# SBUF reuse and wider overlap in the fused graph-attention layernorm: five weight slots, a double-buffered turned block, aliased x and adjacency staging, and mask reloads from the scalar queue

A Trainium2 kernel in raw Bass, reviewed for correctness before it was run.

## The reference

~~~python
import numpy as np
import jax
import jax.numpy as jnp
def _softmax(x, axis=-1):
    return jax.nn.softmax(x, axis=axis)
def _gelu(x):
    return jax.nn.gelu(x, approximate=True)
def _silu(x):
    return jax.nn.silu(x)
def _sigmoid(x):
    return jax.nn.sigmoid(x)
def _layernorm(x, axis=-1, eps=1e-05):
    m = jnp.mean(x, axis=axis, keepdims=True)
    v = jnp.var(x, axis=axis, keepdims=True)
    return (x - m) / jnp.sqrt(v + eps)
def _scatter_add(tgt, idx, src, axis=0):
    return tgt.at[idx].add(src)
def _segment_sum(src, seg, n):
    return jax.ops.segment_sum(src, seg, n)
kernel_name = 'mk_adj_resnorm_d1_adj_r2_cd0312'
def setup_inputs(seed: int=0):
    np.random.seed(seed)
    _w = jnp.asarray
    def _rec_inputs():
        import jax
        import jax.numpy as jnp
        _gk = jax.random.key(seed)
        x = -0.000929 + 1 * jax.random.normal(jax.random.fold_in(_gk, 1), (2048, 256), jnp.float32)
        _a = jax.random.bernoulli(jax.random.fold_in(_gk, 2), 0.00390625, (2048, 2048))
        _af = _a.astype(jnp.float32)
        _af = _af * jax.random.uniform(jax.random.fold_in(_gk, 3), (2048, 2048), jnp.float32, 0.05, 5.22011)
        adj = _af
        return (x, adj)
    x, adj = _rec_inputs()
    def _L0_gnn_setup():
        import jax, jax.numpy as jnp
        import numpy as np
        N = 1024
        HID = 256
        H = 8
        key = jax.random.key(seed)
        ks = jax.random.split(key, 8)
        x = jax.random.normal(ks[0], (N, HID), dtype=jnp.float32)
        sp = jax.random.normal(ks[1], (N, N), dtype=jnp.float32)
        zero_mask = jax.random.uniform(ks[2], (N, N)) < 0.2
        spatial_encoding = jnp.where(zero_mask, 0.0, sp)
        edge_encoding = jax.random.normal(ks[3], (N, N), dtype=jnp.float32)
        s = 1.0 / np.sqrt(HID)
        Wq = jax.random.normal(ks[4], (HID, HID * H), dtype=jnp.float32) * s
        Wk = jax.random.normal(ks[5], (HID, HID * H), dtype=jnp.float32) * s
        Wv = jax.random.normal(ks[6], (HID, HID * H), dtype=jnp.float32) * s
        Wout = jax.random.normal(ks[7], (HID * H, HID), dtype=jnp.float32) * (1.0 / np.sqrt(HID * H))
        return {'x': x, 'spatial_encoding': spatial_encoding, 'edge_encoding': edge_encoding, 'Wq': Wq, 'Wk': Wk, 'Wv': Wv, 'Wout': Wout}
    _L0_gnn_all = _L0_gnn_setup()
    _L0_gnn_in = {k: v for k, v in _L0_gnn_all.items() if k in ('Wq', 'Wk', 'Wv', 'Wout')}
    del _L0_gnn_all
    return {'x': x, 'adj': adj, 'L0_gnn_Wq': _L0_gnn_in['Wq'], 'L0_gnn_Wk': _L0_gnn_in['Wk'], 'L0_gnn_Wv': _L0_gnn_in['Wv'], 'L0_gnn_Wout': _L0_gnn_in['Wout']}
def reference(x, adj, L0_gnn_Wq, L0_gnn_Wk, L0_gnn_Wv, L0_gnn_Wout):
    import jax
    import jax.numpy as jnp
    def _L0_gnn_ref(x, spatial_encoding, edge_encoding, Wq, Wk, Wv, Wout):
        import jax, jax.numpy as jnp
        import numpy as np
        N = 1024
        HID = 256
        H = 8
        n, d = x.shape
        h = Wq.shape[1] // d
        scale = d ** (-0.5)
        q = (x @ Wq).reshape(h, n, d)
        k = (x @ Wk).reshape(h, n, d)
        v = (x @ Wv).reshape(h, n, d)
        a = jnp.einsum('hnd,hmd->hnm', q, k) * scale
        a = a + spatial_encoding + edge_encoding
        mask = spatial_encoding == 0.0
        a = jnp.where(mask, -1000000.0, a)
        a = jax.nn.softmax(a, axis=-1)
        a = jnp.where(mask, 0.0, a)
        out = jnp.einsum('hnm,hmd->hnd', a, v)
        out = out.transpose(1, 0, 2).reshape(n, h * d)
        return out @ Wout
    x = _layernorm(x + _L0_gnn_ref(x, adj, adj, L0_gnn_Wq, L0_gnn_Wk, L0_gnn_Wv, L0_gnn_Wout), axis=-1)
    return x
_drawn_inputs = setup_inputs
def setup_inputs(seed=0):
    import zlib
    import numpy as np
    out = dict(_drawn_inputs(seed))
    spreads = {}
    factors = {}
    for name, (base, spread) in spreads.items():
        noise = np.random.default_rng([zlib.crc32(name.encode()), seed]).standard_normal(out[name].shape)
        drawn = base * np.exp(spread * noise) if base else spread * noise
        out[name] = jnp.asarray(drawn.astype(out[name].dtype))
    for name, factor in factors.items():
        out[name] = (out[name] * factor).astype(out[name].dtype)
    return out
~~~

## The kernel before

This version passed the check below.

~~~python
from contextlib import ExitStack
import concourse.bass as bass
from concourse import mybir
F32 = mybir.dt.float32
F32R = mybir.dt.float32r
U8 = mybir.dt.uint8
ALU = mybir.AluOpType
ACT = mybir.ActivationFunctionType
AX_X = mybir.AxisListType.X
P = 128
BANK = 512
HI, LO = 0, 1
BIG = 2.0 ** 100
FLOOR = -1.0e6
NO_FLOOR = -(2.0 ** 120)
LOWEST = -3.0e38
EPS = 1e-5
QUAD, QUADS = 32, 4
LAG = 3
RING = 6
SLOTS = 6
def graph_attention_layernorm(nc, x, adj, wq, wk, wv, wout, out):
    N, D = x.shape
    H = wq.shape[1] // D
    C = N // (N // H)
    R = N // H
    KC = D // P
    HALVES = R // P
    TILES = C * HALVES
    BANKS = N // BANK
    TPB = BANK // P
    CHUNKS = N // P
    ALL = H * TILES
    SCALE = float(D) ** -0.5
    assert C == H and KC == 2 and HALVES == 2 and BANKS == 4 and BANK == KC * R and TILES == 16
    with ExitStack() as ctx:
        def sem(name):
            return ctx.enter_context(nc.semaphore(name))
        def sbuf(name, shape, dt=F32, where=ctx):
            return where.enter_context(nc.sbuf_tensor(name, shape, dt))
        m_dram = nc.dram_tensor("m_dram", [TILES, P, N], F32, kind="Internal").ap()
        y_acc = sbuf("y_acc", [P, TILES, D])
        ident = sbuf("ident", [P, P])
        k_split = sbuf("k_split", [P, 2, KC, N], F32R)
        v_split = sbuf("v_split", [P, CHUNKS, 2, D], F32R)
        q_split = [sbuf(f"q_split{i}", [P, 2, KC, R], F32R) for i in range(2)]
        vt_split = [sbuf(f"vt_split{i}", [P, 2, KC, R], F32R) for i in range(2)]
        before = ExitStack()
        raw_places = []
        for i in range(SLOTS + 1):
            sbuf(f"high_place{i}", [P, KC, D], where=before)
            raw_places.append(sbuf(f"raw_w{i}", [P, KC, D], where=before))
        raw_slot, raw_wout = raw_places[:SLOTS], raw_places[SLOTS]
        before.close()
        w_slot = [sbuf(f"w_slot{i}", [P, 2, KC, D], F32R) for i in range(SLOTS)]
        w_out = sbuf("w_out", [P, 2, KC, D], F32R)
        x_t = sbuf("x_t", [P, 2, KC, R], F32R)
        raw_x = sbuf("raw_x", [P, HALVES, D])
        m_sb = [sbuf(f"m_sb{i}", [P, N]) for i in range(2)]
        t_p = sbuf("t_p", [P, N])
        blocks = sbuf("blocks", [P, N])
        p_turned = sbuf("p_turned", [P, N])
        p_split = [sbuf(f"p_split{i}", [P, 2, N], F32R) for i in range(2)]
        adj_chunk = [sbuf(f"adj_chunk{i}", [P, BANK]) for i in range(2)]
        zero_mark = sbuf("zero_mark", [P, BANK], U8)
        small = sbuf("small", [P, 180])
        taken = [0]
        def part_of_small(n):
            taken[0] += n
            return small[:, taken[0] - n:taken[0]]
        maxima = part_of_small(TILES * (BANKS + 1)).rearrange("p (t b) -> p t b", t=TILES)
        neg_max, row_sum, floor_exp, rdenom, count, no_mask = (part_of_small(TILES) for _ in range(6))
        chunk_count = part_of_small(BANKS)
        ln = adj_chunk[0]
        bn = ln[:, 0:6]
        mean_var = ln[:, 8:8 + 2 * TILES].rearrange("p (t s) -> p t s", s=2)
        var_eps, std, rstd, newton, inv = (ln[:, 64 + i * TILES:64 + (i + 1) * TILES] for i in range(5))
        y_bank = [ctx.enter_context(nc.psum_tensor(f"y_bank{i}", [P, BANK], F32)) for i in range(2)]
        bank = [ctx.enter_context(nc.psum_tensor(f"bank{i}", [P, BANK], F32)) for i in range(RING)]
        ident_filled, ident_ready = sem("ident_filled"), sem("ident_ready")
        x_loaded = sem("x_loaded")
        w_loaded = [sem(f"w_loaded{i}") for i in range(SLOTS)]
        w_hi, w_lo = sem("w_hi"), sem("w_lo")
        wout_loaded, wout_hi, wout_lo = sem("wout_loaded"), sem("wout_hi"), sem("wout_lo")
        y_init = sem("y_init")
        projected, proj_hi = sem("projected"), sem("proj_hi")
        scores_done = sem("scores_done")
        emptied = [sem(f"emptied{i}") for i in range(RING)]
        max_ready, exp_done, floor_done = sem("max_ready"), sem("exp_done"), sem("floor_done")
        turned = sem("turned")
        shuffled = [sem(f"shuffled{i}") for i in range(QUADS)]
        p_hi, p_lo = sem("p_hi"), sem("p_lo")
        denom_ready, rdenom_ready = sem("denom_ready"), sem("rdenom_ready")
        y_done, y_half, y_added = sem("y_done"), sem("y_half"), sem("y_added")
        adj_loaded = [sem(f"adj_loaded{i}") for i in range(2)]
        marked, m_chunk, counted, floor_part, floors = (sem("marked"), sem("m_chunk"), sem("counted"),
                                                        sem("floor_part"), sem("floors"))
        m_stored = sem("m_stored")
        m_loaded = [sem(f"m_loaded{i}") for i in range(2)]
        bn_ready, mv_ready, ln_var, ln_std = sem("bn_ready"), sem("mv_ready"), sem("ln_var"), sem("ln_std")
        ln_step, normed, stored = sem("ln_step"), sem("normed"), sem("stored")
        adj_rows = adj.rearrange("(f p c) j -> c f p j", f=HALVES, c=C)
        x_tokens = x.rearrange("(f p c) e -> f p c e", f=HALVES, c=C)
        out_tokens = out.rearrange("(f p c) e -> f p c e", f=HALVES, c=C)
        y_tokens = y_acc[:].rearrange("p (c f) e -> p f c e", f=HALVES)
        TERMS = [(a, b, k) for k in range(KC) for a, b in ((HI, HI), (HI, LO), (LO, HI))]
        home, nth, fills = {}, {}, [0] * RING
        def give_home(key):
            r = len(home) % RING
            fills[r] += 1
            home[key] = (r, fills[r])
            if key[0] != "s":
                nth[key] = len(nth)
        w_order = {}
        def in_order(key):
            give_home(key)
            if key[0] in ("k", "q", "vt"):
                w_order[key] = len(w_order)
        VALUES_FROM = LAG
        LAST_Q = 2 * (C - 2)
        TURN_X = LAST_Q + 1
        in_order(("x", 0))
        for tau in range(ALL):
            h, t = divmod(tau, TILES)
            if t == 0:
                for c in range(C):
                    in_order(("k", h, c))
                in_order(("q", h, 0))
            if t == VALUES_FROM:
                for c in range(C + 1):
                    if c < C:
                        in_order(("vt", h, c))
                    if c:
                        in_order(("v", h, c - 1))
            for b in range(BANKS):
                in_order(("s", tau, b))
                if b == 1 and t % 2 == 0 and t <= LAST_Q:
                    in_order(("q", h, t // 2 + 1))
                if b == 1 and t == TURN_X and h + 1 < H:
                    in_order(("x", h + 1))
        w_keys = list(w_order)
        def q_slot(h, c):
            return q_split[(h * C + c) % 2]
        def halves(bank_ap):
            return bank_ap[:].rearrange("p (o r) -> p o r", o=2)
        def place_of(key, part):
            kind, h = key[0], key[1]
            if kind == "x":
                return x_t[:, part]
            if kind == "k":
                return k_split[:, part, :, key[2] * R:(key[2] + 1) * R]
            if kind == "q":
                return q_slot(h, key[2])[:, part]
            if kind == "vt":
                return vt_split[key[2] % 2][:, part]
            return v_split[:, key[2] * HALVES:(key[2] + 1) * HALVES, part, :]
        def w_of(key):
            return w_slot[w_order[key] % SLOTS]
        def rows_of(w, h):
            return w[h * R:(h + 1) * R, :].rearrange("(a p) e -> p a e", p=P)
        def quad(i):
            return slice(i * QUAD, (i + 1) * QUAD)
        def by_chunk(ap):
            return ap.rearrange("p (j i b) -> p j i b", i=QUADS, b=QUAD)
        with nc.Block() as block:
            @block.sync
            def _(sp):
                src = {"k": wk, "q": wq, "vt": wv}
                def load_x(h):
                    if h:
                        sp.wait_ge(projected, nth["x", h - 1] + 1)
                    sp.dma_start(raw_x[:], rows_of(x, h)).then_inc(x_loaded, 16)
                loaded = [0]
                def load_w(upto):
                    while loaded[0] < min(upto, len(w_keys)):
                        n = loaded[0]
                        loaded[0] = n + 1
                        key = w_keys[n]
                        if n >= SLOTS:
                            sp.wait_ge(projected, nth[w_keys[n - SLOTS]] + 1)
                        columns = src[key[0]].rearrange("(k p) n -> p k n", p=P)[:, :, key[2] * D:(key[2] + 1) * D]
                        sp.dma_start(raw_slot[n % SLOTS][:], columns).then_inc(w_loaded[n % SLOTS], 16)
                def load_w_behind(*key):
                    load_w(w_order[key] + SLOTS + 1)
                def load_wout(h):
                    if h:
                        sp.wait_ge(projected, nth["v", h - 1, C - 1] + 1)
                    sp.dma_start(raw_wout[:], rows_of(wout, h)).then_inc(wout_loaded, 16)
                def load_adj(a):
                    if a >= TILES * BANKS:
                        return
                    t, q = divmod(a, BANKS)
                    if a >= 2:
                        sp.wait_ge(m_chunk, a - 1)
                    sp.dma_start(adj_chunk[a % 2][:], adj_rows[t // 2, t % 2][:, q * BANK:(q + 1) * BANK]
                                 ).then_inc(adj_loaded[a % 2], 16)
                def store_m(t):
                    sp.wait_ge(m_chunk, (t + 1) * BANKS)
                    if t:
                        sp.wait_ge(m_stored, 16 * t)
                    sp.dma_start(m_dram[t], m_sb[t % 2][:]).then_inc(m_stored, 16)
                def load_m(tau):
                    sp.wait_ge(max_ready, tau - 1)
                    if tau == TILES:
                        sp.wait_ge(m_stored, 16 * TILES)
                    sp.dma_start(m_sb[tau % 2][:], m_dram[tau % TILES]).then_inc(m_loaded[tau % 2], 16)
                def shuffle(tau, i):
                    if i == 0:
                        sp.wait_ge(turned, tau + 1)
                    if tau:
                        sp.wait_ge(p_lo, 4 * (tau - 1) + i + 1)
                    for j in range(QUADS):
                        sp.dma_start(p_turned[quad(j), i * BANK:(i + 1) * BANK],
                                     blocks[quad(i), j * BANK:(j + 1) * BANK]).then_inc(shuffled[i], 16)
                load_x(0)
                load_w(2)
                load_adj(0)
                load_w(3)
                load_adj(1)
                load_w(SLOTS)
                for a in range(2, BANKS):
                    load_w_behind("k", 0, a - 2)
                    load_adj(a)
                for c in range(2, 6):
                    load_w_behind("k", 0, c)
                load_wout(0)
                for tau in range(ALL + 1):
                    h, t = divmod(tau, TILES)
                    if h == 0:
                        store_m(t)
                        if t == 1:
                            for f in range(HALVES):
                                sp.dma_start(y_tokens[:, f], x_tokens[f]).then_inc(y_init, 16)
                    if TILES <= tau + 1 < ALL:
                        load_m(tau + 1)
                    opens, sums = tau < ALL and t == 0, t == VALUES_FROM
                    if opens:
                        if h:
                            load_wout(h)
                        load_w_behind("k", h, 2)
                    if sums:
                        load_w_behind("vt", h, 1)
                    for i in range(QUADS):
                        if tau:
                            shuffle(tau - 1, i)
                        if h == 0 and t + 1 < TILES:
                            load_adj((t + 1) * BANKS + i)
                        if opens:
                            load_w_behind("k", h, 3 + i)
                        if sums:
                            load_w_behind("vt", h, 2 + i)
                    if opens:
                        load_w_behind("q", h, 0)
                    if sums:
                        load_w_behind("vt", h, C - 1)
                    if tau < ALL and t % 2 == 0 and t <= LAST_Q:
                        load_w_behind("q", h, t // 2 + 1)
                    if t == 1 and h + 1 < H:
                        load_x(h + 1)
                assert loaded[0] == len(w_keys)
                def store_out(first, stop):
                    for f in range(HALVES):
                        sp.dma_start(out_tokens[f][:, first:stop], y_tokens[:, f, first:stop]).then_inc(stored, 16)
                sp.wait_ge(normed, 8)
                store_out(0, 4)
                sp.wait_ge(normed, TILES - 2)
                store_out(4, C - 1)
                for f in range(HALVES):
                    sp.wait_ge(normed, TILES - 1 + f)
                    sp.dma_start(out_tokens[f][:, C - 1], y_tokens[:, f, C - 1]).then_inc(stored, 16)
                sp.wait_ge(stored, 16 * 3 * HALVES)
            @block.tensor
            def _(pe):
                def own(key):
                    r, fill = home[key]
                    if fill > 1:
                        pe.wait_ge(emptied[r], fill - 1)
                    return bank[r]
                def wait_emptied(key):
                    r, fill = home[key]
                    pe.wait_ge(emptied[r], fill)
                def project(key, left, right):
                    dst = own(key)
                    for o in range(2):
                        for i, (a, b, k) in enumerate(TERMS):
                            mm = nc.tensor.matmul(dst[:, o * R:(o + 1) * R], left[:, a, k, o * P:(o + 1) * P],
                                                  right[:, b, k, :], start=(i == 0), stop=(i == len(TERMS) - 1))
                    mm.then_inc(projected, 1)
                def project_x(key):
                    pe.wait_ge(w_lo, w_order[key] + 1)
                    project(key, w_of(key), x_t)
                def turn_x(h):
                    dst = own(("x", h))
                    pe.wait_ge(x_loaded, 16 * (h + 1))
                    for kc in range(KC):
                        for f in range(HALVES):
                            mm = nc.tensor.transpose(dst[:, kc * R + f * P:kc * R + (f + 1) * P],
                                                     raw_x[:, f, kc * P:(kc + 1) * P], ident[:])
                    mm.then_inc(projected, 1)
                def scores(tau, b):
                    h, t = divmod(tau, TILES)
                    f = t % 2
                    dst = own(("s", tau, b))
                    q = q_slot(h, t // 2)
                    if b == 0 and f == 0:
                        wait_emptied(("q", h, t // 2))
                    if t == 0:
                        wait_emptied(("k", h, 2 * b))
                        wait_emptied(("k", h, 2 * b + 1))
                    for i, (a, kk, k) in enumerate(TERMS):
                        mm = nc.tensor.matmul(dst[:], q[:, a, k, f * P:(f + 1) * P],
                                              k_split[:, kk, k, b * BANK:(b + 1) * BANK],
                                              start=(i == 0), stop=(i == len(TERMS) - 1))
                    mm.then_inc(scores_done, 1)
                def values(tau, g):
                    h, t = divmod(tau, TILES)
                    y = y_bank[tau % 2]
                    if g == 0:
                        pe.wait_ge(p_lo, 4 * (tau + 1))
                        if tau >= 2:
                            pe.wait_ge(y_added, tau - 1)
                    if t == 0:
                        wait_emptied(("v", h, 2 * g))
                        wait_emptied(("v", h, 2 * g + 1))
                    for j in range(TPB * g, TPB * (g + 1)):
                        hi, lo = (p_split[tau % 2][:, part, j * P:(j + 1) * P] for part in (HI, LO))
                        first, last = j == 0, j == CHUNKS - 1
                        if first:
                            nc.tensor.matmul(y[:], hi, v_split[:, j].rearrange("p s d -> p (s d)"),
                                             start=True, stop=False)
                        nc.tensor.matmul(y[:, 0:D], lo, v_split[:, j, HI], start=False, stop=False)
                        if not first:
                            mm = nc.tensor.matmul(y[:], hi, v_split[:, j].rearrange("p s d -> p (s d)"),
                                                  start=False, stop=last)
                    if g == BANKS - 1:
                        mm.then_inc(y_done, 1)
                pe.wait_ge(ident_ready, 1)
                turn_x(0)
                wait_emptied(("x", 0))
                for tau in range(ALL + LAG):
                    h, t = divmod(tau, TILES)
                    if tau < ALL and t == 0:
                        if h:
                            wait_emptied(("x", h))
                        for c in range(C):
                            project_x(("k", h, c))
                        project_x(("q", h, 0))
                    if tau < ALL and t == VALUES_FROM:
                        pe.wait_ge(wout_lo, h + 1)
                        for c in range(C + 1):
                            if c < C:
                                project_x(("vt", h, c))
                            if c:
                                wait_emptied(("vt", h, c - 1))
                                project(("v", h, c - 1), vt_split[(c - 1) % 2], w_out)
                    for g in range(BANKS):
                        if tau < ALL:
                            scores(tau, g)
                            if g == 1 and t % 2 == 0 and t <= LAST_Q:
                                project_x(("q", h, t // 2 + 1))
                            if g == 1 and t == TURN_X and h + 1 < H:
                                turn_x(h + 1)
                        if tau >= LAG:
                            values(tau - LAG, g)
            @block.gpsimd
            def _(pool):
                nc.gpsimd.memset(t_p[:, 0:P], 1.0).then_inc(ident_filled, 1)
                pool.wait_ge(ident_filled, 1)
                nc.gpsimd.affine_select(out=ident[:], in_=t_p[:, 0:P], compare_op=ALU.is_equal, fill=0.0, base=0,
                                        pattern=[[-1, P]], channel_multiplier=1).then_inc(ident_ready, 1)
                split = [0]
                def lo_w(upto):
                    while split[0] < min(upto, len(w_keys)):
                        n = split[0]
                        split[0] = n + 1
                        w = w_slot[n % SLOTS]
                        pool.wait_ge(w_hi, n + 1)
                        nc.gpsimd.tensor_tensor(w[:, LO], raw_slot[n % SLOTS][:], w[:, HI].bitcast(F32),
                                                ALU.subtract).then_inc(w_lo, 1)
                def lo_wout(h):
                    pool.wait_ge(wout_hi, h + 1)
                    nc.gpsimd.tensor_tensor(w_out[:, LO], raw_wout[:], w_out[:, HI].bitcast(F32),
                                            ALU.subtract).then_inc(wout_lo, 1)
                def lo_p(tau, i):
                    hi, lo = (by_chunk(p_split[tau % 2][:, part])[:, :, i, :] for part in (HI, LO))
                    pool.wait_ge(p_hi, 4 * tau + i + 1)
                    nc.gpsimd.tensor_tensor(lo, p_turned[:, i * BANK:(i + 1) * BANK].rearrange(
                        "p (j b) -> p j b", b=QUAD), hi.bitcast(F32), ALU.subtract).then_inc(p_lo, 1)
                lo_w(3)
                for tau in range(ALL + LAG):
                    h, t = divmod(tau, TILES)
                    if tau < ALL and t == 0:
                        for c in range(C):
                            lo_w(w_order["k", h, c] + 4)
                            if c % 2 == 1 and tau:
                                lo_p(tau - 2, c // 2)
                        lo_w(w_order["q", h, 0] + 4)
                        lo_wout(h)
                    if tau < ALL and t == VALUES_FROM:
                        for c in range(C):
                            lo_w(w_order["vt", h, c] + 4)
                            if c % 2 == 1:
                                lo_p(tau - 2, c // 2)
                    for i in range(QUADS):
                        if 2 <= tau < ALL + 2 and not (tau < ALL and t in (0, VALUES_FROM)):
                            lo_p(tau - 2, i)
                    if tau < ALL and t % 2 == 0 and t <= LAST_Q:
                        lo_w(w_order["q", h, t // 2 + 1] + 5)
            @block.scalar
            def _(act):
                split = [0]
                def hi_w(upto):
                    while split[0] < min(upto, len(w_keys)):
                        n = split[0]
                        split[0] = n + 1
                        w = w_slot[n % SLOTS]
                        act.wait_ge(w_loaded[n % SLOTS], 16 * (n // SLOTS + 1))
                        nc.scalar.activation(w[:, HI], raw_slot[n % SLOTS][:], ACT.Copy).then_inc(w_hi, 1)
                def hi_wout(h):
                    act.wait_ge(wout_loaded, 16 * (h + 1))
                    nc.scalar.activation(w_out[:, HI], raw_wout[:], ACT.Copy).then_inc(wout_hi, 1)
                def hi_of(key):
                    act.wait_ge(projected, nth[key] + 1)
                    nc.scalar.activation(place_of(key, HI), halves(bank[home[key][0]]), ACT.Copy,
                                         scale=SCALE / 2 if key[0] == "q" else 1.0).then_inc(proj_hi, 1)
                def exp_tile(tau):
                    t = tau % TILES
                    act.wait_ge(max_ready, tau + 1)
                    nc.scalar.activation(t_p[:], t_p[:], ACT.Exp, bias=neg_max[:, t:t + 1], scale=1.0,
                                         accum_out=row_sum[:, t:t + 1]).then_inc(exp_done, 1)
                    nc.scalar.activation(floor_exp[:, t:t + 1], maxima[:, t, BANKS:BANKS + 1], ACT.Exp,
                                         bias=neg_max[:, t:t + 1], scale=1.0).then_inc(floor_done, 1)
                def hi_p(tau, i):
                    if i == 0 and tau >= 2:
                        act.wait_ge(y_done, tau - 1)
                    act.wait_ge(shuffled[i], 64 * (tau + 1))
                    nc.scalar.activation(by_chunk(p_split[tau % 2][:, HI])[:, :, i, :],
                                         p_turned[:, i * BANK:(i + 1) * BANK].rearrange("p (j b) -> p j b", b=QUAD),
                                         ACT.Copy).then_inc(p_hi, 1)
                def sqrt_of(part, tiles):
                    act.wait_ge(ln_var, part + 1)
                    nc.scalar.activation(std[:, tiles], var_eps[:, tiles], ACT.Sqrt).then_inc(ln_std, 1)
                hi_of(("x", 0))
                hi_w(3)
                for tau in range(ALL + LAG):
                    h, t = divmod(tau, TILES)
                    if 1 <= tau <= ALL:
                        exp_tile(tau - 1)
                    if tau < ALL and t == 0:
                        for c in range(C):
                            hi_of(("k", h, c))
                            hi_w(w_order["k", h, c] + 4)
                            if c % 2 == 1 and tau:
                                hi_p(tau - 2, c // 2)
                        hi_of(("q", h, 0))
                        hi_w(w_order["q", h, 0] + 4)
                        hi_wout(h)
                    if tau < ALL and t == VALUES_FROM:
                        for c in range(C + 1):
                            if c < C:
                                hi_of(("vt", h, c))
                                hi_w(w_order["vt", h, c] + 4)
                            if c:
                                hi_of(("v", h, c - 1))
                            if c % 2 == 1:
                                hi_p(tau - 2, c // 2)
                    for i in range(QUADS):
                        if 2 <= tau < ALL + 2 and not (tau < ALL and t in (0, VALUES_FROM)):
                            hi_p(tau - 2, i)
                    if tau < ALL and t % 2 == 0 and t <= LAST_Q:
                        hi_of(("q", h, t // 2 + 1))
                        hi_w(w_order["q", h, t // 2 + 1] + 5)
                    if t == TURN_X and h + 1 < H:
                        hi_of(("x", h + 1))
                sqrt_of(0, slice(0, TILES - 1))
                sqrt_of(1, slice(TILES - 1, TILES))
            @block.vector
            def _(dve):
                def lo_of(key):
                    r = home[key][0]
                    dve.wait_ge(proj_hi, nth[key] + 1)
                    hi = place_of(key, HI).bitcast(F32)
                    if key[0] == "q":
                        nc.vector.scalar_tensor_tensor(out=place_of(key, LO), in0=halves(bank[r]), scalar=SCALE / 2,
                                                       in1=hi, op0=ALU.mult, op1=ALU.subtract
                                                       ).then_inc(emptied[r], 1)
                    else:
                        nc.vector.tensor_tensor(place_of(key, LO), halves(bank[r]), hi, ALU.subtract
                                                ).then_inc(emptied[r], 1)
                def score(tau, b):
                    r, t = home["s", tau, b][0], tau % TILES
                    dve.wait_ge(scores_done, BANKS * tau + b + 1)
                    if b == 0 and tau >= TILES:
                        dve.wait_ge(m_loaded[tau % 2], 16 * (tau // 2 - TILES // 2 + 1))
                    if b == 0 and tau:
                        dve.wait_ge(turned, tau)
                    if tau < TILES:
                        dve.wait_ge(m_chunk, (tau + 1) * BANKS)
                    nc.vector.tensor_tensor_reduce(out=t_p[:, b * BANK:(b + 1) * BANK], in0=bank[r][:],
                                                   in1=m_sb[tau % 2][:, b * BANK:(b + 1) * BANK], scale=2.0,
                                                   scalar=LOWEST, op0=ALU.add, op1=ALU.max,
                                                   accum_out=maxima[:, t, b:b + 1]).then_inc(emptied[r], 1)
                def row_max(tau):
                    t = tau % TILES
                    for b in range(BANKS):
                        r, fill = home["s", tau, b]
                        dve.wait_ge(emptied[r], fill)
                    if tau < TILES:
                        dve.wait_ge(floors, tau + 1)
                    nc.vector.tensor_reduce(neg_max[:, t:t + 1], maxima[:, t], AX_X, ALU.max,
                                            negate=True).then_inc(max_ready, 1)
                def turn(tau):
                    if tau:
                        for i in range(QUADS):
                            dve.wait_ge(shuffled[i], 64 * tau)
                    dve.wait_ge(exp_done, tau + 1)
                    nc.vector.transpose(blocks[:].rearrange("p (q j b) -> p j q b", q=QUADS, b=QUAD),
                                        t_p[:].rearrange("p (j q b) -> p j q b", q=QUADS, b=QUAD)
                                        ).then_inc(turned, 1)
                def denominator(tau):
                    t = tau % TILES
                    dve.wait_ge(floor_done, tau + 1)
                    nc.vector.scalar_tensor_tensor(out=row_sum[:, t:t + 1], in0=floor_exp[:, t:t + 1],
                                                   scalar=count[:, t:t + 1], in1=row_sum[:, t:t + 1],
                                                   op0=ALU.mult, op1=ALU.add).then_inc(denom_ready, 1)
                    dve.wait_ge(denom_ready, tau + 1)
                    nc.vector.reciprocal(rdenom[:, t:t + 1], row_sum[:, t:t + 1]).then_inc(rdenom_ready, 1)
                def add_y(tau):
                    t = tau % TILES
                    y = y_acc[:, t, :]
                    if tau == 0:
                        dve.wait_ge(y_init, 32)
                    dve.wait_ge(rdenom_ready, tau + 1)
                    dve.wait_ge(y_done, tau + 1)
                    nc.vector.scalar_tensor_tensor(out=y, in0=y_bank[tau % 2][:, 0:D], scalar=rdenom[:, t:t + 1], in1=y,
                                                   op0=ALU.mult, op1=ALU.add).then_inc(y_half, 1)
                    dve.wait_ge(y_half, tau + 1)
                    nc.vector.scalar_tensor_tensor(out=y, in0=y_bank[tau % 2][:, D:2 * D], scalar=rdenom[:, t:t + 1],
                                                   in1=y, op0=ALU.mult, op1=ALU.add).then_inc(y_added, 1)
                def build(t, q):
                    a = t * BANKS + q
                    rows = BANK // C
                    dve.wait_ge(adj_loaded[a % 2], 16 * (a // 2 + 1))
                    if a:
                        dve.wait_ge(m_chunk, a)
                    nc.vector.tensor_scalar(zero_mark[:], adj_chunk[a % 2][:], 0.0, None, ALU.is_equal, ALU.add,
                                            accum_out=chunk_count[:, q:q + 1]).then_inc(marked, 1)
                    if q == 0 and t >= 2:
                        dve.wait_ge(m_stored, 16 * (t - 1))
                    dve.wait_ge(marked, a + 1)
                    nc.vector.scalar_tensor_tensor(
                        out=m_sb[t % 2][:].rearrange("p (c r) -> p c r", c=C)[:, :, q * rows:(q + 1) * rows],
                        in0=zero_mark[:].rearrange("p (r c) -> p c r", c=C), scalar=-BIG,
                        in1=adj_chunk[a % 2][:].rearrange("p (r c) -> p c r", c=C),
                        op0=ALU.mult, op1=ALU.add).then_inc(m_chunk, 1)
                    if q == BANKS - 1:
                        nc.vector.tensor_reduce(count[:, t:t + 1], chunk_count, AX_X, ALU.add).then_inc(counted, 1)
                        dve.wait_ge(counted, t + 1)
                        nc.vector.tensor_scalar(no_mask[:, t:t + 1], count[:, t:t + 1], 0.0, NO_FLOOR,
                                                ALU.is_equal, ALU.mult).then_inc(floor_part, 1)
                        dve.wait_ge(floor_part, t + 1)
                        nc.vector.tensor_scalar(maxima[:, t, BANKS:BANKS + 1], no_mask[:, t:t + 1], FLOOR, None,
                                                ALU.add).then_inc(floors, 1)
                def moments(t):
                    dve.wait_ge(y_added, (H - 1) * TILES + t + 1)
                    if t:
                        dve.wait_ge(mv_ready, t)
                    nc.vector.bn_stats(bn, y_acc[:, t, :]).then_inc(bn_ready, 1)
                    dve.wait_ge(bn_ready, t + 1)
                    nc.vector.bn_aggr(mean_var[:, t, :], bn).then_inc(mv_ready, 1)
                def all_vars(part, tiles):
                    dve.wait_ge(mv_ready, tiles.stop)
                    nc.vector.tensor_scalar(var_eps[:, tiles], mean_var[:, tiles, 1], EPS, None,
                                            ALU.add).then_inc(ln_var, 1)
                def inverse_std(part, tiles):
                    dve.wait_ge(ln_std, part + 1)
                    nc.vector.reciprocal(rstd[:, tiles], std[:, tiles]).then_inc(ln_step, 1)
                    dve.wait_ge(ln_step, 5 * part + 1)
                    nc.vector.tensor_tensor(newton[:, tiles], rstd[:, tiles], rstd[:, tiles],
                                            ALU.mult).then_inc(ln_step, 1)
                    dve.wait_ge(ln_step, 5 * part + 2)
                    nc.vector.tensor_tensor(inv[:, tiles], newton[:, tiles], var_eps[:, tiles],
                                            ALU.mult).then_inc(ln_step, 1)
                    dve.wait_ge(ln_step, 5 * part + 3)
                    nc.vector.tensor_scalar(newton[:, tiles], inv[:, tiles], -0.5, 1.5, ALU.mult,
                                            ALU.add).then_inc(ln_step, 1)
                    dve.wait_ge(ln_step, 5 * part + 4)
                    nc.vector.tensor_tensor(inv[:, tiles], newton[:, tiles], rstd[:, tiles],
                                            ALU.mult).then_inc(ln_step, 1)
                    dve.wait_ge(ln_step, 5 * part + 5)
                def normalise(first, stop):
                    for t in range(first, stop):
                        nc.vector.tensor_scalar(y_acc[:, t, :], y_acc[:, t, :], mean_var[:, t, 0:1], inv[:, t:t + 1],
                                                ALU.subtract, ALU.mult).then_inc(normed, 1)
                lo_of(("x", 0))
                for tau in range(ALL + LAG + 1):
                    h, t = divmod(tau, TILES)
                    if tau > LAG:
                        add_y(tau - LAG - 1)
                        if tau - LAG - 1 >= (H - 1) * TILES:
                            moments((tau - LAG - 1) % TILES)
                    if tau < ALL and t == 0:
                        lo_of(("k", h, 0))
                        if tau:
                            lo_of(("k", h, 1))
                            turn(tau - 1)
                        else:
                            build(0, 0)
                            lo_of(("k", h, 1))
                        for c in range(2, C):
                            lo_of(("k", h, c))
                            if tau == 0 and c % 2 == 0:
                                build(0, c // 2)
                        lo_of(("q", h, 0))
                    elif tau < ALL and t == VALUES_FROM:
                        lo_of(("vt", h, 0))
                        turn(tau - 1)
                        for c in range(1, C + 1):
                            if c < C:
                                lo_of(("vt", h, c))
                            lo_of(("v", h, c - 1))
                            if tau < TILES and c % 2 == 0:
                                build(t + 1, c // 2 - 1)
                    elif 1 <= tau <= ALL:
                        turn(tau - 1)
                    for b in range(BANKS):
                        if tau < ALL:
                            score(tau, b)
                            if b == 0 and tau:
                                denominator(tau - 1)
                            if b == 2 and t % 2 == 0 and t <= LAST_Q:
                                lo_of(("q", h, t // 2 + 1))
                            if b == 2 and t == TURN_X and h + 1 < H:
                                lo_of(("x", h + 1))
                            if b == BANKS - 1:
                                row_max(tau)
                            if tau + 1 < TILES and t != VALUES_FROM:
                                build(t + 1, b)
                    if tau == ALL:
                        denominator(tau - 1)
                all_vars(0, slice(0, TILES - 1))
                all_vars(1, slice(TILES - 1, TILES))
                inverse_std(0, slice(0, TILES - 1))
                normalise(0, TILES - 1)
                inverse_std(1, slice(TILES - 1, TILES))
                normalise(TILES - 1, TILES)
_INS = ["x", "adj", "L0_gnn_Wq", "L0_gnn_Wk", "L0_gnn_Wv", "L0_gnn_Wout"]
def kernel(**inputs):
    import numpy as _np
    import concourse.bacc as _bacc
    from concourse.bass_utils import run_bass_kernel_spmd as _run
    nc = _bacc.Bacc("TRN2", target_bir_lowering=False, num_devices=1)
    arrays, args = {}, []
    for name in _INS:
        a = _np.ascontiguousarray(inputs[name])
        arrays[f"in_{name}_dram"] = a
        args.append(nc.dram_tensor(f"in_{name}_dram", a.shape, mybir.dt.from_np(a.dtype), kind="ExternalInput").ap())
    args.append(nc.dram_tensor("out_0_dram", inputs["x"].shape, F32, kind="ExternalOutput").ap())
    graph_attention_layernorm(nc, *args)
    r = _run(nc, [arrays], core_ids=[0])
    return r.results[0]["out_0_dram"]
~~~

## The change

The change frees SBUF by dropping to five weight slots, by staging raw x in the low half of `x_t`, and by staging adjacency chunks in the last four tiles of `y_acc`, which are initialised later. The freed space pays for a second `blocks` buffer, so the vector engine can turn the next tile while the shuffle DMAs of the previous one still run. Mask reloads move from the sync queue to the scalar queue, behind the exponent that already waits for the row maximum. Weight loads are issued ahead of the shuffles so that the shorter ring stays fed.

~~~diff
--- before.py
+++ after.py
@@ -17,9 +17,9 @@
 EPS = 1e-5
 QUAD, QUADS = 32, 4
 LAG = 3
 RING = 6
-SLOTS = 6
+SLOTS = 5
 def graph_attention_layernorm(nc, x, adj, wq, wk, wv, wout, out):
     N, D = x.shape
     H = wq.shape[1] // D
     C = N // (N // H)
@@ -49,20 +49,22 @@
         raw_places = []
         for i in range(SLOTS + 1):
             sbuf(f"high_place{i}", [P, KC, D], where=before)
             raw_places.append(sbuf(f"raw_w{i}", [P, KC, D], where=before))
+        sbuf("high_place_x", [P, HALVES, D], where=before)
+        raw_x = sbuf("raw_x", [P, HALVES, D], where=before)
         raw_slot, raw_wout = raw_places[:SLOTS], raw_places[SLOTS]
         before.close()
         w_slot = [sbuf(f"w_slot{i}", [P, 2, KC, D], F32R) for i in range(SLOTS)]
         w_out = sbuf("w_out", [P, 2, KC, D], F32R)
         x_t = sbuf("x_t", [P, 2, KC, R], F32R)
-        raw_x = sbuf("raw_x", [P, HALVES, D])
         m_sb = [sbuf(f"m_sb{i}", [P, N]) for i in range(2)]
         t_p = sbuf("t_p", [P, N])
-        blocks = sbuf("blocks", [P, N])
+        blocks = [sbuf(f"blocks{i}", [P, N]) for i in range(2)]
         p_turned = sbuf("p_turned", [P, N])
         p_split = [sbuf(f"p_split{i}", [P, 2, N], F32R) for i in range(2)]
-        adj_chunk = [sbuf(f"adj_chunk{i}", [P, BANK]) for i in range(2)]
+        Y_LATE = TILES - 4
+        adj_chunk = [y_acc[:, Y_LATE + 2 * i:Y_LATE + 2 * i + 2, :].rearrange("p a d -> p (a d)") for i in range(2)]
         zero_mark = sbuf("zero_mark", [P, BANK], U8)
         small = sbuf("small", [P, 180])
         taken = [0]
         def part_of_small(n):
@@ -70,9 +72,9 @@
             return small[:, taken[0] - n:taken[0]]
         maxima = part_of_small(TILES * (BANKS + 1)).rearrange("p (t b) -> p t b", t=TILES)
         neg_max, row_sum, floor_exp, rdenom, count, no_mask = (part_of_small(TILES) for _ in range(6))
         chunk_count = part_of_small(BANKS)
-        ln = adj_chunk[0]
+        ln = sbuf("ln", [P, 144])
         bn = ln[:, 0:6]
         mean_var = ln[:, 8:8 + 2 * TILES].rearrange("p (t s) -> p t s", s=2)
         var_eps, std, rstd, newton, inv = (ln[:, 64 + i * TILES:64 + (i + 1) * TILES] for i in range(5))
         y_bank = [ctx.enter_context(nc.psum_tensor(f"y_bank{i}", [P, BANK], F32)) for i in range(2)]
@@ -81,9 +83,9 @@
         x_loaded = sem("x_loaded")
         w_loaded = [sem(f"w_loaded{i}") for i in range(SLOTS)]
         w_hi, w_lo = sem("w_hi"), sem("w_lo")
         wout_loaded, wout_hi, wout_lo = sem("wout_loaded"), sem("wout_hi"), sem("wout_lo")
-        y_init = sem("y_init")
+        y_init, y_late = sem("y_init"), sem("y_late")
         projected, proj_hi = sem("projected"), sem("proj_hi")
         scores_done = sem("scores_done")
         emptied = [sem(f"emptied{i}") for i in range(RING)]
         max_ready, exp_done, floor_done = sem("max_ready"), sem("exp_done"), sem("floor_done")
@@ -167,9 +169,9 @@
             def _(sp):
                 src = {"k": wk, "q": wq, "vt": wv}
                 def load_x(h):
                     if h:
-                        sp.wait_ge(projected, nth["x", h - 1] + 1)
+                        sp.wait_ge(projected, nth["q", h - 1, C - 1] + 1)
                     sp.dma_start(raw_x[:], rows_of(x, h)).then_inc(x_loaded, 16)
                 loaded = [0]
                 def load_w(upto):
                     while loaded[0] < min(upto, len(w_keys)):
@@ -191,28 +193,23 @@
                         return
                     t, q = divmod(a, BANKS)
                     if a >= 2:
                         sp.wait_ge(m_chunk, a - 1)
-                    sp.dma_start(adj_chunk[a % 2][:], adj_rows[t // 2, t % 2][:, q * BANK:(q + 1) * BANK]
+                    sp.dma_start(adj_chunk[a % 2], adj_rows[t // 2, t % 2][:, q * BANK:(q + 1) * BANK]
                                  ).then_inc(adj_loaded[a % 2], 16)
                 def store_m(t):
                     sp.wait_ge(m_chunk, (t + 1) * BANKS)
                     if t:
                         sp.wait_ge(m_stored, 16 * t)
                     sp.dma_start(m_dram[t], m_sb[t % 2][:]).then_inc(m_stored, 16)
-                def load_m(tau):
-                    sp.wait_ge(max_ready, tau - 1)
-                    if tau == TILES:
-                        sp.wait_ge(m_stored, 16 * TILES)
-                    sp.dma_start(m_sb[tau % 2][:], m_dram[tau % TILES]).then_inc(m_loaded[tau % 2], 16)
                 def shuffle(tau, i):
                     if i == 0:
                         sp.wait_ge(turned, tau + 1)
                     if tau:
                         sp.wait_ge(p_lo, 4 * (tau - 1) + i + 1)
                     for j in range(QUADS):
                         sp.dma_start(p_turned[quad(j), i * BANK:(i + 1) * BANK],
-                                     blocks[quad(i), j * BANK:(j + 1) * BANK]).then_inc(shuffled[i], 16)
+                                     blocks[tau % 2][quad(i), j * BANK:(j + 1) * BANK]).then_inc(shuffled[i], 16)
                 load_x(0)
                 load_w(2)
                 load_adj(0)
                 load_w(3)
@@ -229,34 +226,37 @@
                     if h == 0:
                         store_m(t)
                         if t == 1:
                             for f in range(HALVES):
-                                sp.dma_start(y_tokens[:, f], x_tokens[f]).then_inc(y_init, 16)
-                    if TILES <= tau + 1 < ALL:
-                        load_m(tau + 1)
+                                sp.dma_start(y_tokens[:, f, :Y_LATE // 2], x_tokens[f][:, :Y_LATE // 2]
+                                             ).then_inc(y_init, 16)
+                        if t == TILES - 1:
+                            for f in range(HALVES):
+                                sp.dma_start(y_tokens[:, f, Y_LATE // 2:], x_tokens[f][:, Y_LATE // 2:]
+                                             ).then_inc(y_late, 16)
                     opens, sums = tau < ALL and t == 0, t == VALUES_FROM
                     if opens:
                         if h:
                             load_wout(h)
                         load_w_behind("k", h, 2)
                     if sums:
                         load_w_behind("vt", h, 1)
                     for i in range(QUADS):
+                        if opens:
+                            load_w_behind("k", h, 3 + i)
+                        if sums:
+                            load_w_behind("vt", h, 2 + i)
                         if tau:
                             shuffle(tau - 1, i)
                         if h == 0 and t + 1 < TILES:
                             load_adj((t + 1) * BANKS + i)
-                        if opens:
-                            load_w_behind("k", h, 3 + i)
-                        if sums:
-                            load_w_behind("vt", h, 2 + i)
                     if opens:
                         load_w_behind("q", h, 0)
                     if sums:
                         load_w_behind("vt", h, C - 1)
                     if tau < ALL and t % 2 == 0 and t <= LAST_Q:
                         load_w_behind("q", h, t // 2 + 1)
-                    if t == 1 and h + 1 < H:
+                    if t == LAST_Q and h + 1 < H:
                         load_x(h + 1)
                 assert loaded[0] == len(w_keys)
                 def store_out(first, stop):
                     for f in range(HALVES):
@@ -439,14 +439,20 @@
                                          ACT.Copy).then_inc(p_hi, 1)
                 def sqrt_of(part, tiles):
                     act.wait_ge(ln_var, part + 1)
                     nc.scalar.activation(std[:, tiles], var_eps[:, tiles], ACT.Sqrt).then_inc(ln_std, 1)
+                def load_m(tau):
+                    if tau == TILES:
+                        act.wait_ge(m_stored, 16 * TILES)
+                    act.dma_start(m_sb[tau % 2][:], m_dram[tau % TILES]).then_inc(m_loaded[tau % 2], 16)
                 hi_of(("x", 0))
                 hi_w(3)
                 for tau in range(ALL + LAG):
                     h, t = divmod(tau, TILES)
                     if 1 <= tau <= ALL:
                         exp_tile(tau - 1)
+                    if TILES <= tau + 1 < ALL:
+                        load_m(tau + 1)
                     if tau < ALL and t == 0:
                         for c in range(C):
                             hi_of(("k", h, c))
                             hi_w(w_order["k", h, c] + 4)
@@ -509,13 +515,13 @@
                         dve.wait_ge(floors, tau + 1)
                     nc.vector.tensor_reduce(neg_max[:, t:t + 1], maxima[:, t], AX_X, ALU.max,
                                             negate=True).then_inc(max_ready, 1)
                 def turn(tau):
-                    if tau:
+                    if tau >= 2:
                         for i in range(QUADS):
-                            dve.wait_ge(shuffled[i], 64 * tau)
+                            dve.wait_ge(shuffled[i], 64 * (tau - 1))
                     dve.wait_ge(exp_done, tau + 1)
-                    nc.vector.transpose(blocks[:].rearrange("p (q j b) -> p j q b", q=QUADS, b=QUAD),
+                    nc.vector.transpose(blocks[tau % 2][:].rearrange("p (q j b) -> p j q b", q=QUADS, b=QUAD),
                                         t_p[:].rearrange("p (j q b) -> p j q b", q=QUADS, b=QUAD)
                                         ).then_inc(turned, 1)
                 def denominator(tau):
                     t = tau % TILES
@@ -529,8 +535,10 @@
                     t = tau % TILES
                     y = y_acc[:, t, :]
                     if tau == 0:
                         dve.wait_ge(y_init, 32)
+                    if tau == Y_LATE:
+                        dve.wait_ge(y_late, 32)
                     dve.wait_ge(rdenom_ready, tau + 1)
                     dve.wait_ge(y_done, tau + 1)
                     nc.vector.scalar_tensor_tensor(out=y, in0=y_bank[tau % 2][:, 0:D], scalar=rdenom[:, t:t + 1], in1=y,
                                                    op0=ALU.mult, op1=ALU.add).then_inc(y_half, 1)
@@ -542,17 +550,17 @@
                     rows = BANK // C
                     dve.wait_ge(adj_loaded[a % 2], 16 * (a // 2 + 1))
                     if a:
                         dve.wait_ge(m_chunk, a)
-                    nc.vector.tensor_scalar(zero_mark[:], adj_chunk[a % 2][:], 0.0, None, ALU.is_equal, ALU.add,
+                    nc.vector.tensor_scalar(zero_mark[:], adj_chunk[a % 2], 0.0, None, ALU.is_equal, ALU.add,
                                             accum_out=chunk_count[:, q:q + 1]).then_inc(marked, 1)
                     if q == 0 and t >= 2:
                         dve.wait_ge(m_stored, 16 * (t - 1))
                     dve.wait_ge(marked, a + 1)
                     nc.vector.scalar_tensor_tensor(
                         out=m_sb[t % 2][:].rearrange("p (c r) -> p c r", c=C)[:, :, q * rows:(q + 1) * rows],
                         in0=zero_mark[:].rearrange("p (r c) -> p c r", c=C), scalar=-BIG,
-                        in1=adj_chunk[a % 2][:].rearrange("p (r c) -> p c r", c=C),
+                        in1=adj_chunk[a % 2].rearrange("p (r c) -> p c r", c=C),
                         op0=ALU.mult, op1=ALU.add).then_inc(m_chunk, 1)
                     if q == BANKS - 1:
                         nc.vector.tensor_reduce(count[:, t:t + 1], chunk_count, AX_X, ALU.add).then_inc(counted, 1)
                         dve.wait_ge(counted, t + 1)
~~~

## The check

The check is the build for the chip, then a run in the instruction-level simulator with its race detector on. The run must end, and the outputs must be finite and agree with the reference within bounds. The ways it can end:

A. it passes
B. a data race: two accesses to the same memory (SBUF, PSUM or DRAM) that nothing orders, a PSUM bank conflict among them
C. a semaphore race: a wait that different increments can meet, or an increment or clear that is not ordered with a wait and can change what the wait sees
D. deadlock or hang: instructions wait on each other for ever, whether the build finds the cycle, the simulator stops, or the run times out
E. NaN or inf turns up in an output or on the way
F. wrong values: finite, but they differ from the reference by more than the check allows
G. a read of memory that was never written or still holds another tile's data, or an access out of bounds
H. the build refuses the kernel: no space, an operand or instruction that the hardware rules do not allow, or a check of the builder such as low-precision accumulation
I. the chip stops the program with an error

## The review, before the run

Sizes: H = 8, TILES = 16, ALL = 128. Weights per head in order are k0–k7 (indices 0–7), q0–q2 (8–10), vt0–vt7 (11–18), q3–q7 (19–23).

**Five slots, deadlock.** `load_w_behind(key)` loads through index key+5 and waits until `key` is projected. The scalar engine splits through key+3 (`+ 4`), or key+4 after q1–q7 (`+ 5`).
- t = 3: `hi_w` after vt5 needs index 19, issued behind vt3 at i = 1. After vt6 it needs 20 (behind vt4, i = 2). After vt7 it needs 21 (behind vt5, i = 3).
- `shuffle(tau-1, 3)` needs `lo_p(tau-2, 3)`, which follows that vt7 split. The load now precedes the shuffle in the loop, so there is no cycle.
- t = 0: k7 needs index 10 (behind k5, i = 2) and q0 needs 11 (behind k6, i = 3).
- First head: index 11 sits behind `load_adj(6)`, which needs `m_chunk` 5, so `build(1,0)`, so `score(0,0)`. `hi_of(q0)` comes before the split of index 11, so scores can run. Closed.
- First head, t = 3: `build(4,q)` needs chunk 16+q, issued after `shuffle(2,q)`. The required `hi_p(1,q)` depends on v0, v2, v4, v6, whose DVE inputs precede that build. Closed.
- After q_c, the split through +4 was loaded behind the previous key.

**Slot reuse.** Load n waits for `projected` of n-5. `w_loaded[n % SLOTS]` counts 16*(n//5+1). The raw slot stays in the LO half.

**raw_x in `x_t[:, LO]`.** Six 4 KiB places precede `high_place_x`, so `raw_x` lands at 26–28 KiB of the group, the LO half of `x_t`. The last reader of `x_t` for a head is q7 at t = 12. `load_x` waits `nth["q", h - 1, C - 1] + 1`. `turn_x` runs at t = 13 after `x_loaded`. The LO write follows `proj_hi`, hence the transposes. Ordered.

**blocks.** `turn(tau)` overwrites what `shuffle(tau-2)` read and waits 64*(tau-1) on all four semaphores. `shuffle(tau-1, i)` is issued only after `p_lo` of tau-2, which follows the scalar wait for 64*(tau-1). Its increments therefore cannot fill in for the earlier ones.

**Adjacency in `y_acc`.** The chunks cover tiles 12–15. `y_init` covers tiles 0–11 in two DMAs, 32. `y_late` is issued after `store_m(15)`, which waits `m_chunk` 64, so every build has read its chunk. `add_y(12)` waits 32 on `y_late`; earlier `add_y` calls touch tiles 0–10 while the last builds run (`build(15, q)` is at DVE trip 14, with `add_y(10)` at most), always below 12.

**load_m on the scalar queue.** This place deserves the least trust, because the explicit `max_ready` wait is gone. `load_m(tau+1)` follows `exp_tile(tau-1)`, whose `act.wait_ge(max_ready, tau + 1)` amounts to at least tau. That means `score(tau-1)`, the last reader of the same `m_sb` parity, has finished. It holds provided a wait on the scalar queue also holds a later DMA on that queue, which in-order issue gives. `load_m(16)` waits `m_stored` 256, covering the DRAM data and the stores' reads of both `m_sb` buffers. SP reaches `store_m(15)` without needing scalar trip 15. The `m_loaded` counts match: 16 at tau 16 and 17, 32 at 18.

**Ordering lost elsewhere.** The weaker `turn` wait and SP's dropped `max_ready` wait leave nothing uncovered: `add_y` uses `y_done`, lo writes use `proj_hi`, and shuffles use `turned` and `p_lo`.

**Space.** The old total is about 212,688 bytes per partition. The change is -4096 -2048 -4096 +8192 +576, giving about 211,216, under 208 KiB.

**ln.** Column indices reach 144, equal to the width. Every field is written before it is read.

**Build rules and numerics.** A DMA from the scalar queue is a legal hardware-descriptor path, as the Trainium skill's "DMA: Bandwidth & Descriptors" states. The transfers are plain fp32. The arithmetic is unchanged.

Chances: A 83%, B 6%, C 2%, D 4%, E 1%, F 1%, G 1%, H 2%, I 0%.

Forecast: A

## The result

The version passed the check. It also gave the right result on a Trainium2 chip.

## An earlier try

An earlier version of this change deadlocked:

~~~text
DeadlockException: Deadlock detected!
simulate(): machine quiescent with 26 timeline(s) still parked — deadlock:
  core 0 I-15168: parked on SemWait { wait: SyncWait { sync_type: semaphore, id: 108, ant_name: Some("w_hi"), wait_mode: sem_ge_imm, wait_value: Some(22), wait_reg: None }, receive_overhead_ns: 35 }
  core 0 I-15170: parked on DeviceAcquire { device: Engine { engine: Pool, component: WAIT_STAGE }, role: OTHER, parts: DeviceParts { mask: 65535, mode: 0 } }
  core 0 I-15172: parked on DeviceAcquire { device: Engine { engine: Pool, component: WAIT_STAGE }, role: OTHER, parts: DeviceParts { mask: 65535, mode: 0 } }
  core 0 I-15174: parked on DeviceAcquire { device: Engine { engine: Pool, component: WAIT_STAGE }, role: OTHER, parts: DeviceParts { mask: 65535, mode: 0 } }
  core 0 I-15176: parked on DeviceAcquire { device: Engine { engine: Pool, component: WAIT_STAGE }, role: OTHER, parts: DeviceParts { mask: 65535, mode: 0 } }
  core 0 I-15178: parked on DeviceAcquire { device: Engine { engine: Pool, component: WAIT_STAGE }, role: OTHER, parts: DeviceParts { mask: 65535, mode: 0 } }
[cut]
~~~

From that version to this one:

~~~diff
--- before.py
+++ after.py
@@ -73,7 +73,7 @@
         maxima = part_of_small(TILES * (BANKS + 1)).rearrange("p (t b) -> p t b", t=TILES)
         neg_max, row_sum, floor_exp, rdenom, count, no_mask = (part_of_small(TILES) for _ in range(6))
         chunk_count = part_of_small(BANKS)
-        ln = m_sb[0]
+        ln = sbuf("ln", [P, 144])
         bn = ln[:, 0:6]
         mean_var = ln[:, 8:8 + 2 * TILES].rearrange("p (t s) -> p t s", s=2)
         var_eps, std, rstd, newton, inv = (ln[:, 64 + i * TILES:64 + (i + 1) * TILES] for i in range(5))
@@ -241,14 +241,14 @@
                     if sums:
                         load_w_behind("vt", h, 1)
                     for i in range(QUADS):
+                        if opens:
+                            load_w_behind("k", h, 3 + i)
+                        if sums:
+                            load_w_behind("vt", h, 2 + i)
                         if tau:
                             shuffle(tau - 1, i)
                         if h == 0 and t + 1 < TILES:
                             load_adj((t + 1) * BANKS + i)
-                        if opens:
-                            load_w_behind("k", h, 3 + i)
-                        if sums:
-                            load_w_behind("vt", h, 2 + i)
                     if opens:
                         load_w_behind("q", h, 0)
                     if sums:
~~~

## Why

**Weight loads ahead of the shuffles.** The earlier try decides this point. Weight order in one head is k0–k7 (0–7), q0–q2 (8–10), vt0–vt7 (11–18), q3–q7 (19–23). `load_w(w_order[key] + SLOTS + 1)` loads through key+5 when `SLOTS = 5`. The reported wait is `w_hi` at 22, which is weight 21 of head 0. Pool first asks for it in trip 3 at c = 7, in `lo_w(w_order["vt", h, c] + 4)`, because 18 + 4 = 22.

The code order in that trip of the earlier try was as follows.
- Pool: the split of weight 21 comes first, then `lo_p(tau - 2, c // 2)`, which is `lo_p(1, 3)`.
- Scalar: `hi_w` for weight 21 comes first, then `hi_p(1, 3)`.
- Sync, at i = 3: `shuffle(2, 3)` came first, then `load_w_behind("vt", h, 5)`, the call that loads weight 21.

`shuffle(2, 3)` waits for `p_lo` at 4·1 + 3 + 1 = 8, which `lo_p(1, 3)` gives. Sync therefore waited for Pool, Pool for scalar, and scalar for a load that sync had placed behind its own wait. The dump shows Pool's wait. The sync and scalar entries are not in the printed part, so those two links come from the code.

The present order puts `load_w_behind("vt", h, 2 + i)` before `shuffle(tau - 1, i)`. That load waits only for vt5 to be projected. The projection needs weight 16, which Pool splits at c = 2. With six slots weight 21 was loaded behind vt4, at i = 2. That explains why the old order passed before the ring was shortened.

**Raw x inside `x_t`.** `raw_x` occupies the LO half of `x_t`, so a load must follow the last projection that reads it. `sp.wait_ge(projected, nth["q", h - 1, C - 1] + 1)` says so, since q7 is the last projection of a head. Keeping both the old wait on `("x", h - 1)` and the call at t == 1 would let the DMA overwrite an operand still in use. At the new place, the `load_w_behind` for q7 just before the call already makes sync wait for q7, so there the new wait states an order that already holds. Keeping the call at t == 1 with the new wait would block sync before shuffles the tensor engine needs to reach q7. Neither is run.

**Two `blocks` buffers.** `turn(tau)` waits for `64 * (tau - 1)` on all four semaphores, so `shuffle(tau - 2)` has finished reading the same buffer. `shuffle(tau - 1, i)` starts only after `p_lo` for tile tau-2, which follows scalar's wait for that same count. Later increments cannot stand in for earlier ones.

**Adjacency chunks in `y_acc`.** They cover tiles 12–15. The late x load follows `store_m(15)`, which waits for `m_chunk` at 64, after the last `build` has read its chunk. `add_y(12)` waits for `y_late` at 32.

**Mask reload on the scalar queue.** `load_m(tau + 1)` follows `exp_tile(tau - 1)`, which waits for `max_ready` at tau. `score(tau - 1)`, the last reader of that `m_sb` buffer, is then finished. Tile 16 also waits for all sixteen stores.

**`ln`.** The earlier try also had `ln = m_sb[0]`. `moments` starts at vector trip 116, while even tiles still pass through `m_sb[0]` up to 126, so statistics and mask would have overwritten each other. That try stopped in head 0, so this second fault is not run. `sbuf("ln", [P, 144])` removes it.

The two repairs were made together. No run tests either one alone, and the counting above is what separates them.

## On a chip

A simulator pass shows one set of timings, and engine and DMA timing on the chip may differ. Here the result states that the version also gave the right result on a Trainium2 chip. How many runs that covers, and whether it was faster, nothing shown says.

## The review in hindsight

The forecast was right. The deciding step is "After vt7 it needs 21 (behind vt5, i = 3)", followed by "The load now precedes the shuffle in the loop, so there is no cycle." This is exactly the cycle on which the earlier try stopped, found from the index table without seeing that try. Counting split-ahead against load-ahead for the late vt keys, for k7 and q0 at t = 0, after each q, and in the first head is what supports the conclusion.

The ranking can be questioned, though the pass does not show it wrong. The review says the mask reload "deserves the least trust" and gives a race more weight than a deadlock. Its own counts show the weight path was the tight one: with five slots, weight 21 has to be issued before the shuffle of the same step, and the old order would have closed a loop. The line on `ln` checks only its width and that fields are written first. It does not say why a separate buffer is needed once `adj_chunk[0]` belongs to `y_acc`.

## What to carry to other kernels

When a prefetch ring is shortened, recount for every consumer which call loads the item it needs next, and check whether that call sits behind a wait the consumer itself must satisfy later. A program order that passed with one more slot can deadlock with one fewer. When a buffer is laid over another, move the load's wait to the last reader of the shared bytes, and move the call in program order to match. Check the other direction too: the next write of the underlying buffer must follow the last reader of the laid-over data.
